# A change to a kernel

A Trainium2 kernel in raw Bass. Each change is traced through the code before it is run; then its result is given, and at the end why.

## The inputs

From the reference program:

~~~python
kernel_name = 'mk_xattn_ffn_d2_seqx_r8_d521d8'
~~~

The reference program's inputs, by name, type and shape:

~~~text
x: float32 [4, 256, 256]
ctx_1024: float32 [4, 256, 128]
L0_xattn_Wq: float32 [128, 128]
L0_xattn_bq: float32 [128]
L0_xattn_Wk: float32 [128, 128]
L0_xattn_bk: float32 [128]
L0_ffn_W0: float32 [1024, 256]
L0_ffn_bias0: float32 [1024]
L0_ffn_W1: float32 [256, 1024]
L0_ffn_bias1: float32 [256]
L1_xattn_in_proj_w: float32 [256, 128]
L1_xattn_conv_w: float32 [256, 1, 4]
L1_xattn_conv_b: float32 [256]
L1_xattn_x_proj_w: float32 [40, 256]
L1_xattn_dt_proj_w: float32 [256, 8]
L1_xattn_dt_proj_b: float32 [256]
L1_xattn_A_log: float32 [256, 16]
L1_xattn_D: float32 [256]
L1_ffn_gate_w: float32 [64, 256]
L1_ffn_gu_w: float32 [64, 128, 256]
L1_ffn_dp_w: float32 [64, 256, 64]
L1_ffn_sh_gate_w: float32 [64, 256]
L1_ffn_sh_up_w: float32 [64, 256]
L1_ffn_sh_down_w: float32 [256, 64]
L1_ffn_sh_gate1_w: float32 [1, 256]
~~~

## The kernel

This version passes the check below. Parts that the changes do not touch are left out, as marked.

~~~python
from contextlib import ExitStack
import concourse.bass as bass
from concourse import mybir
ALU = mybir.AluOpType
ACT = mybir.ActivationFunctionType
F32 = mybir.dt.float32
F32R = mybir.dt.float32r
F16 = mybir.dt.float16
AX_X = mybir.AxisListType.X
P = 128
B, L, D = 4, 256, 256
C = 128
T = B * L
NT = T // P
HALF = 512
F = 1024
FT = F // P
NS = 16
NG = 2
UPB = NS // NG
UNITS = B * UPB
HRING = 4
R = 8
LO = 64
XROWS = LO + R + 2 * NS
NE, NI = 64, 64
NP = NE // 2
TURNS = NP + 1
GW = NE + 1
EPS = 1e-5
LOWEST = -3.0e38
BQ, BK, B0, CB, DB, AL, DD = 0, 1, 2, 10, 12, 14, 46
NCOL = 48
SCAN_B, SCAN_C, SCAN_Y = 4, 5, 7
L0_BANKS = (0, 1, 2, 3, 6)
ACC, GATE, UP, WBC = (0, 1, 2, 3), 4, 5, 6
L0_USES = ([("qk", i) for i in range(4)] + [("xin", 0), ("xin", 1), ("en", 0), ("en", 1)]
           + [("xd", 0), ("dt", 0), ("dt", 1), ("en", 2), ("en", 3), ("xin", 2), ("xin", 3)]
           + [("xt", b) for b in range(B)] + [("xd", 1), ("dt", 2), ("dt", 3)]
           + [("attT", b) for b in range(B)] + [("xm", b) for b in range(B)] + [("x16", b) for b in range(B)]
           + [("up", k) for k in range(FT)] + [("up", FT), ("up", FT + 1), ("dn", 0), ("dn", 1)]
           + [("up", k) for k in range(FT + 2, 2 * FT)] + [("dn", 2), ("dn", 3)]
           + [("yT", 0), ("yT", 1), ("hT", 0), ("hT", 1), ("lg", 0), ("WT", 0), ("sT", 0)]
           + [("yT", 2), ("yT", 3), ("hT", 2), ("hT", 3), ("lg", 1), ("WT", 1), ("sT", 1)])
BANK = {use: L0_BANKS[i % len(L0_BANKS)] for i, use in enumerate(L0_USES)}
BEFORE = {use: L0_USES[i - len(L0_BANKS)] for i, use in enumerate(L0_USES) if i >= len(L0_BANKS)}
def build(nc, x_in, ctx_in, wqk_in, cols_in, inproj_in, conv_in, xproj_in, dtproj_in, w0_in, w1_in, b1_in,
          gate_in, experts_in, wrow, out):
    with ExitStack() as stack:
        def sb(name, shape, dt, at=stack):
            return at.enter_context(nc.sbuf_tensor(name, shape, dt))
        def sem(name):
            return stack.enter_context(nc.semaphore(name))
        PS = stack.enter_context(nc.psum_tensor("PS", [P, 8, HALF], F32))
        X = sb("X", [P, NT, D], F32)
        XN = sb("XN", [P, NT, D], F32)
# ... lines 57 to 65 left out
        XT = sb("XT", [P, 2, T], F32)
        gate = sb("gate", [P, 2, GW], F32)
        sel = sb("sel", [XROWS, 2 * NS, P], F32R)
        xd = sb("xd", [XROWS, T], F32R)
# ... lines 70 to 73 left out
        dtu = sb("dtu", [P, 2, T], F32)
        dA = sb("dA", [P, 2, 2, NG, L], F32)
        H = sb("H", [P, HRING, 2, NG, L], F32)
# ... lines 77 to 79 left out
        w0hi = sb("w0hi", [P, 2, F], F32R, l0)
        w0lo = sb("w0lo", [P, 2, F], F32R, l0)
        w1hi = sb("w1hi", [P, FT, D], F32R, l0)
# ... lines 83 to 93 left out
        attT = sb("attT", [P, B, 2, L], F32, two)
# ... lines 95 to 101 left out
        corr = sb("corr", [P, 4, HALF], F32, three_)
# ... lines 103 to 111 left out
        hid16 = sb("hid16", [P, 4, HALF], F16, l0)
        hid = sb("hid", [P, FT, HALF], F32R, l0)
        l0.close()
        w0raw = silz[:, :, :].rearrange("p t d -> p (t d)")
        w1raw = attT[:, :, :, :].rearrange("p b m l -> p (b m l)")
# ... lines 117 to 145 left out
        moe.close()
        moT = [XN[:, 4 * hf:4 * hf + 4].rearrange("p (h a) d -> p h (a d)", h=2) for hf in range(2)]
        names = """d_ctx d_x d_vec d_prep d_w0 d_w1 d_b1 d_gate d_raw0 d_raw1 d_wr0 d_wr1 d_early d_in d_wrow d_out
            g_ident g_pads g_xp g_id16 g_sel1 g_corr g_diag g_sel4 g_self g_w0 g_w1 g_hid g_zero g_Ch g_gu g_dp g_alo
            v_self v_var0 v_var1 v_var2 v_var3 v_ln0 v_ln1 v_ln2 v_ln3 v_eps v_winc v_w0 v_w1 v_mo v_xt v_mx v_att v_xd v_dtlow
            v_x1 v_r v_x16 v_dt v_ffn v_x2 v_negA v_dBu v_scan v_gated v_x3 v_hT v_lg v_top v_W v_sg v_WT v_sgT
            v_gu v_dp v_act1 v_act2 v_x4
# ... lines 153 to 155 left out
            t_gate t_up2 t_wbc t_down t_moT""".split()
        S = {n: sem(n) for n in names}
        (d_ctx, d_x, d_vec, d_prep, d_w0, d_w1, d_b1, d_gate, d_raw0, d_raw1, d_wr0, d_wr1, d_early, d_in, d_wrow, d_out,
         g_ident, g_pads, g_xp, g_id16, g_sel1, g_corr, g_diag, g_sel4, g_self, g_w0, g_w1, g_hid, g_zero, g_Ch, g_gu, g_dp, g_alo,
         v_self, v_var0, v_var1, v_var2, v_var3, v_ln0, v_ln1, v_ln2, v_ln3, v_eps, v_winc, v_w0, v_w1, v_mo, v_xt, v_mx, v_att, v_xd, v_dtlow,
         v_x1, v_r, v_x16, v_dt, v_ffn, v_x2, v_negA, v_dBu, v_scan, v_gated, v_x3, v_hT, v_lg, v_top, v_W, v_sg, v_WT, v_sgT,
         v_gu, v_dp, v_act1, v_act2, v_x4,
# ... lines 163 to 168 left out
        READ = {"xin": (a_u, 1), "qk": (a_qk, 1), "xd": (v_xd, 1), "dt": (v_r, 1), "xt": (v_xt, 1), "en": (a_ex, 2),
                "attT": (a_attT, 1), "xm": (v_x1, 1), "x16": (v_x16, 1), "up": (a_gelu, 1), "dn": (v_ffn, 1),
                "yT": (v_x3, 1), "hT": (a_hT, 1), "lg": (v_lg, 1), "WT": (v_WT, 1), "sT": (v_sgT, 1)}
        CREDIT, YCREDIT = 4, 2 * HRING
        def plain(ap):
            return ap.bitcast(F32)
        def flat(ap):
            return ap.rearrange("p k g m -> p (k g m)")
        def tok(m):
            return slice(m * HALF, (m + 1) * HALF)
        def bank(name, i):
            return PS[:, BANK[name, i]]
        def lnbuf(i):
            return ys[:, :, :].rearrange("p (c t) l -> p c (t l)", c=2)[:, i % 2, tok(i // 2)]
        def two_tiles(ap):
            return ap.rearrange("p (m l) -> p m l", m=2)
# ... lines 185 to 196 left out
            def load_experts(i, at):
                sp.dma_start(raw[i][:, :], experts_in[bass.ds(at, 1)].rearrange("o p n -> (o p) n")).then_inc(d_raw[i], 16)
            def load_rows(i, at):
                src = wrow[bass.ds(2 * at, 2)].rearrange("e s t -> (e s) t")
                sp.dma_start(plain(wr4[i][:, :]), src).then_inc(d_wr[i], 16)
# ... lines 202 to 214 left out
            def load_turn(i, t):
                sp.wait_ge(g_gu, t - 1)
                sp.wait_ge(g_dp, t - 1)
                load_experts(i, t)
                sp.wait_ge(t_wbc, 2 * t - 2)
                load_rows(i, t)
# ... lines 221 to 229 left out
        def _(pool):
            g = [0]
            def link(ins):
                g[0] += 1
                ins.then_inc(g_self, 1)
                pool.wait_ge(g_self, g[0])
# ... lines 236 to 238 left out
            nc.gpsimd.affine_select(out=ident[:, :], in_=ident[:, :], compare_op=ALU.not_equal, fill=1.0,
                                    base=0, pattern=[[-1, P]], channel_multiplier=1).then_inc(g_ident, 1)
            link(nc.gpsimd.memset(sel1[:, :], 0.0))
            link(nc.gpsimd.affine_select(out=sel1[:, :], in_=sel1[:, :], compare_op=ALU.not_equal, fill=1.0,
                                         base=-R, pattern=[[-1, 2 * NS]], channel_multiplier=1))
            nc.gpsimd.affine_select(out=sel1[:, :], in_=sel1[:, :], compare_op=ALU.not_equal, fill=1.0,
                                    base=-R - LO, pattern=[[-1, 2 * NS]], channel_multiplier=1).then_inc(g_sel1, 1)
            pool.wait_ge(d_prep, 32)
            for at in (0, LO):
                nc.gpsimd.tensor_copy(xproj2[:, :, at:at + R + 2 * NS], xproj[:, :, :]).then_inc(g_xp, 1)
            nc.gpsimd.memset(dA[:, :, :, :, 0:1], 0.0).then_inc(g_zero, 1)
            nc.gpsimd.memset(plain(zero[:, :]), 0.0).then_inc(g_zero, 1)
            pool.wait_ge(g_ident, 1)
            pool.wait_ge(d_vec, 16)
            for c in range(2):
                nc.gpsimd.tensor_scalar(diagD[:, c], ident[:, :], cols[:, DD + c:DD + c + 1], None, ALU.mult).then_inc(g_diag, 1)
            nc.gpsimd.tensor_copy(ident16[:, :], ident[:, :]).then_inc(g_id16, 1)
            def softplus_rest(i):
                hf, c = i // 2, i % 2
                pool.wait_ge(a_e, i + 1)
                e = dtu[:, c, tok(hf)]
                link(nc.gpsimd.tensor_scalar(corr[:, i], e, 1.0, -1.0, ALU.add, ALU.add))
                nc.gpsimd.tensor_tensor(corr[:, i], e, corr[:, i], ALU.subtract).then_inc(g_corr, 1)
            softplus_rest(0)
            softplus_rest(1)
            for ready, rawt, hi, lo, done in ((v_w0, w0raw, w0hi, w0lo, g_w0), (v_w1, w1raw, w1hi, w1lo, g_w1)):
                pool.wait_ge(ready, 1)
                nc.gpsimd.tensor_tensor(lo[:, :, :].rearrange("p k f -> p (k f)"), rawt,
                                        plain(hi[:, :, :]).rearrange("p k f -> p (k f)"), ALU.subtract).then_inc(done, 1)
            pool.sem_inc(g_Ch, CREDIT)
            def times_C(b, j):
                for c in range(2):
                    pool.wait_ge(a_C, UPB * b + (j + 1))
                    pool.wait_ge(v_scan, 2 * UPB * b + (2 * j + c + 1 + CREDIT))
                    nc.gpsimd.tensor_tensor(H[:, j % HRING, c], H[:, j % HRING, c], Csb[:, j % 2],
                                            ALU.mult).then_inc(g_Ch, 1)
            def hidden(ks):
                for k in ks:
                    pool.wait_ge(a_gelu, k + 1)
                    if k >= FT:
                        pool.wait_ge(t_dn, 2)
                    nc.gpsimd.tensor_copy(hid[:, k % FT], hid16[:, k % 4]).then_inc(g_hid, 1)
            after = {5: range(0, 4), 6: range(4, 8), 9: range(8, 10), 10: range(10, 13), 11: range(13, 16)}
            for n in range(UNITS):
                times_C(n // UPB, n % UPB)
                if n == 0:
                    softplus_rest(2)
                    softplus_rest(3)
                hidden(after.get(n, ()))
            pool.wait_ge(v_ffn, 4)
            link(nc.gpsimd.memset(sel4[:, :], 0.0))
            view = sel4[:, :].rearrange("r (e m) -> r e m", e=2)
            for r in range(2):
                link(nc.gpsimd.affine_select(out=view, in_=view, compare_op=ALU.not_equal, fill=1.0, base=-r,
                                             pattern=[[-2, 2], [0, NI]], channel_multiplier=1))
            nc.gpsimd.tensor_copy(sel4r[:, :], sel4[:, :]).then_inc(g_sel4, 1)
            def gu_lo(i, turn):
                pool.wait_ge(v_gu, turn + 1)
                nc.gpsimd.tensor_tensor(flat(gulo[i][:, :, :, :]), raw[i][:, 0:4 * P], plain(flat(guhi[i][:, :, :, :])),
                                        ALU.subtract).then_inc(g_gu, 1)
            def dp_lo(i, turn):
                pool.wait_ge(v_dp, turn + 1)
                nc.gpsimd.tensor_tensor(dplo[i][:, :], raw[i][:, 4 * P:], plain(dphi[i][:, :]), ALU.subtract).then_inc(g_dp, 1)
            def act_lo(m, k, reuse=True):
                pool.wait_ge(a_ahi, k + 1)
                if reuse:
                    pool.wait_ge(t_down, k - 1)
                nc.gpsimd.tensor_tensor(alo[m][:, :], act2[m][:, :], plain(ahi[m][:, :]), ALU.subtract).then_inc(g_alo, 1)
            def turn(i, t, reuse=True, more=True):
                if more:
                    gu_lo(1 - i, t + 1)
                act_lo(0, 2 * t, reuse)
                if more:
                    dp_lo(1 - i, t + 1)
                act_lo(1, 2 * t + 1, reuse)
# ... lines 314 to 322 left out
        def _(act):
            a = [0]
            def link(ins):
                a[0] += 1
                ins.then_inc(a_self, 1)
                act.wait_ge(a_self, a[0])
# ... lines 329 to 331 left out
            def root(i, hf, tiles):
                act.wait_ge(v_var[i], hf + 1)
                nc.scalar.activation(std[:, i, tiles], mv[:, i, tiles, 1], ACT.Sqrt,
                                     bias=cols[:, NCOL:NCOL + 1]).then_inc(a_std[i], 1)
            def silu_u(i):
                hf, c = i // 2, i % 2
                act.wait_ge(t_xin, i + 1)
                nc.scalar.activation(u[:, c, tok(hf)], bank("xin", i), ACT.Silu,
                                     bias=cols[:, CB + c:CB + c + 1]).then_inc(a_u, 1)
            def softplus(hf):
                for c in range(2):
                    i = 2 * hf + c
                    act.wait_ge(v_r, i + 1)
                    link(nc.scalar.activation(dtu[:, c, tok(hf)], dt[:, c, tok(hf)], ACT.Abs))
                    nc.scalar.activation(dtu[:, c, tok(hf)], dtu[:, c, tok(hf)], ACT.Exp, scale=-1.0).then_inc(a_e, 1)
                for c in range(2):
                    i = 2 * hf + c
                    act.wait_ge(a_e, i + 1)
                    nc.scalar.activation(lnbuf(i), dtu[:, c, tok(hf)], ACT.Ln, bias=1.0).then_inc(a_ln, 1)
            def unit(b, j):
                act.wait_ge(t_C, UPB * b + (j + 1))
                act.wait_ge(g_Ch, 2 * UPB * b + (2 * j + 2))
                act.wait_ge(v_scan, 2 * UPB * b + (2 * j + 2))
                nc.scalar.activation(Csb[:, j % 2].rearrange("p n l -> p (n l)"), PS[:, SCAN_C], ACT.Copy).then_inc(a_C, 1)
                for c in range(2):
                    for n in range(NG):
                        s = j * NG + n
                        ins = nc.scalar.activation(dA[:, j % 2, c, n, 1:], dt[:, c, bass.ds(b * L + 1, L - 1)], ACT.Exp,
                                                   scale=negA[:, c, s:s + 1])
                    ins.then_inc(a_dA, 1)
            def take_y(b):
                nc.scalar.activation(ys[:, bass.ds(2 * b, 2), :], two_tiles(PS[:, SCAN_Y]), ACT.Copy).then_inc(a_ys, 1)
            def exp_energy(b):
                act.wait_ge(v_mx, b + 1)
                for m in range(2):
                    nc.scalar.activation(att[:, b, m], bank("en", b)[:, m * L:(m + 1) * L], ACT.Exp,
                                         bias=negmx[:, b, m:m + 1], accum_out=esum[:, b, m:m + 1]).then_inc(a_ex, 1)
            act.wait_ge(g_sel1, 1)
            nc.scalar.activation(sel[:, :, :], sel1[:, :].unsqueeze(2).broadcast_to([XROWS, 2 * NS, P]), ACT.Copy).then_inc(a_sel, 1)
            act.wait_ge(d_vec, 16)
# ... lines 372 to 374 left out
                act.wait_ge(t_qk, i + 1)
                nc.scalar.activation((qT, kT)[i // 2][:, tok(i % 2)], bank("qk", i), ACT.Identity,
                                     bias=cols[:, BQ + i // 2:BQ + i // 2 + 1]).then_inc(a_qk, 1)
            silu_u(0)
            silu_u(1)
            exp_energy(0)
            exp_energy(1)
            softplus(0)
            act.wait_ge(v_eps, 1)
            root(0, 0, slice(0, NT))
            exp_energy(2)
            exp_energy(3)
            act.sem_inc(a_ys, 1)
            act.wait_ge(g_zero, 1)
            act.wait_ge(v_negA, 1)
            act.wait_ge(v_dt, 2)
            unit(0, 0)
            silu_u(2)
            silu_u(3)
            softplus(1)
            unit(0, 1)
            act.wait_ge(g_w1, 1)
            for b in range(B):
                act.wait_ge(t_attT, b + 1)
                nc.scalar.activation(attT[:, b].rearrange("p m l -> p (m l)"), bank("attT", b), ACT.Copy).then_inc(a_attT, 1)
            def gelu(ks):
                for k in ks:
                    act.wait_ge(t_up, k + 1)
                    if k >= 4:
                        act.wait_ge(g_hid, k - 3)
                    nc.scalar.activation(hid16[:, k % 4], bank("up", k), ACT.Gelu,
                                         bias=cols[:, B0 + k % FT:B0 + k % FT + 1]).then_inc(a_gelu, 1)
            def silu_z(hf):
                act.wait_ge(v_ln[2], 4 * hf + 4)
                nc.scalar.activation(silz[:, 4 * hf:4 * hf + 4], XN[:, 4 * hf:4 * hf + 4], ACT.Silu).then_inc(a_silz, 1)
            def transposed(b):
                act.wait_ge(t_hT, b + 1)
                nc.scalar.activation(XT[:, :, b * L:(b + 1) * L], two_tiles(bank("hT", b)), ACT.Copy).then_inc(a_hT, 1)
            def exp_logits(hf):
                act.wait_ge(v_top, hf + 1)
                for t in range(4):
                    nc.scalar.activation(pexp[:, hf, t], logit[:, hf, t, 0:NE], ACT.Exp, bias=nmax[:, hf, t:t + 1]).then_inc(a_pexp, 1)
                nc.scalar.activation(sg[:, hf], logit[:, hf, :, NE], ACT.Exp, scale=-1.0).then_inc(a_sg, 1)
            for n in range(2, UNITS):
                unit(n // UPB, n % UPB)
                if n == 3:
                    root(1, 0, slice(0, NT))
                if n == 5:
                    act.wait_ge(v_dt, 4)
                gelu({5: range(0, 4), 6: range(4, 8), 7: range(8, 10), 10: range(10, 13), 11: range(13, 16)}.get(n, ()))
                if n in (9, 17, 25):
                    act.wait_ge(t_ys, 2 * (n - 1) + YCREDIT)
                    take_y(n // UPB - 1)
                if n == 12:
                    root(2, 0, slice(0, 4))
                    act.wait_ge(g_w0, 1)
                    silu_z(0)
                if n == 15:
# ... lines 433 to 447 left out
            def act_step(m, k, reuse=True):
                act.wait_ge(t_gate, k + 1)
                if reuse:
                    act.wait_ge(v_act2, k - 1)
                nc.scalar.activation(sil[m][:, :], PS[:, GATE], ACT.Silu).then_inc(a_sil, 1)
                act.wait_ge(v_act2, k + 1)
                if reuse:
                    act.wait_ge(t_down, k - 1)
                nc.scalar.activation(ahi[m][:, :], act2[m][:, :], ACT.Copy).then_inc(a_ahi, 1)
# ... lines 457 to 465 left out
        def _(dve):
            v = [0]
            def link(ins):
                v[0] += 1
                ins.then_inc(v_self, 1)
                dve.wait_ge(v_self, v[0])
            def moments(i, tiles):
                for t in tiles:
                    ins = nc.vector.bn_stats(stats[:, i, t], X[:, t])
                link(ins)
                for t in tiles:
                    ins = nc.vector.bn_aggr(mv[:, i, t], stats[:, i, t])
                ins.then_inc(v_var[i], 1)
            def normalise(i, hf, tiles, dst):
                dve.wait_ge(a_std[i], hf + 1)
                t0, t1 = tiles[0], tiles[-1] + 1
                link(nc.vector.reciprocal(rstd[:, i, t0:t1], std[:, i, t0:t1]))
                for t in tiles:
                    nc.vector.tensor_scalar(dst[:, t], X[:, t], mv[:, i, t, 0:1], rstd[:, i, t:t + 1],
                                            ALU.subtract, ALU.mult).then_inc(v_ln[i], 1)
            def take_xd(m):
                dve.wait_ge(t_xd, m + 1)
                nc.vector.tensor_copy(dtlow[:, tok(m)], bank("xd", m)[0:R]).then_inc(v_dtlow, 1)
                link(nc.vector.tensor_copy(xd[:, tok(m)], bank("xd", m)[0:XROWS]))
                nc.vector.tensor_tensor(xd[LO:XROWS, tok(m)], bank("xd", m)[LO:XROWS], plain(xd[LO:XROWS, tok(m)]),
                                        ALU.subtract).then_inc(v_xd, 1)
            def dt_bias(i):
                hf, c = i // 2, i % 2
                dve.wait_ge(t_dt, i + 1)
                nc.vector.tensor_scalar(dt[:, c, tok(hf)], bank("dt", i), cols[:, DB + c:DB + c + 1], None, ALU.add).then_inc(v_r, 1)
            def dt_finish(i):
                hf, c = i // 2, i % 2
                dve.wait_ge(a_ln, i + 1)
                r, e, ln = dt[:, c, tok(hf)], dtu[:, c, tok(hf)], lnbuf(i)
                link(nc.vector.scalar_tensor_tensor(r, r, 0.0, ln, ALU.max, ALU.add))
                dve.wait_ge(g_corr, i + 1)
                link(nc.vector.tensor_tensor(r, r, corr[:, i], ALU.add))
                nc.vector.tensor_tensor(e, r, u[:, c, tok(hf)], ALU.mult).then_inc(v_dt, 1)
            def unit_dBu(b, j):
                dve.wait_ge(t_B, UPB * b + (j + 1))
                dve.wait_ge(t_ys, 2 * UPB * b + (2 * j + 2))
                for c in range(2):
                    nc.vector.tensor_tensor(H[:, j % HRING, c], two_tiles(PS[:, SCAN_B]),
                                            dtu[:, c, bass.ds(b * L, L)].unsqueeze(1).broadcast_to([P, NG, L]),
                                            ALU.mult).then_inc(v_dBu, 1)
            def unit_scan(b, j):
                for c in range(2):
                    dve.wait_ge(v_dBu, 2 * UPB * b + (2 * j + c + 1))
                    dve.wait_ge(a_dA, 2 * UPB * b + (2 * j + c + 1))
                    states = H[:, j % HRING, c].rearrange("p n l -> p (n l)")
                    nc.vector.tensor_tensor_scan(states, dA[:, j % 2, c].rearrange("p n l -> p (n l)"), states,
                                                 0.0, ALU.mult, ALU.add).then_inc(v_scan, 1)
            def add_to_x(name, b, arrived, done):
                dve.wait_ge(arrived, b + 1)
                nc.vector.tensor_tensor(X[:, 2 * b:2 * b + 2], two_tiles(bank(name, b)), X[:, 2 * b:2 * b + 2],
                                        ALU.add).then_inc(done, 1)
            def ffn_out(i):
                dve.wait_ge(t_dn, i + 1)
                nc.vector.tensor_tensor(e16[:, 2 * i:2 * i + 2], two_tiles(bank("dn", i)),
                                        b1[:, :].unsqueeze(1).broadcast_to([P, 2, D]), ALU.add).then_inc(v_ffn, 1)
                dve.wait_ge(v_ffn, i + 1)
                nc.vector.tensor_tensor(X[:, 2 * i:2 * i + 2], e16[:, 2 * i:2 * i + 2], X[:, 2 * i:2 * i + 2],
                                        ALU.add).then_inc(v_x2, 1)
            def gate_y(b):
                dve.wait_ge(a_ys, b + 2)
                dve.wait_ge(a_silz, b // 2 + 1)
                nc.vector.tensor_tensor(ys[:, 2 * b:2 * b + 2], ys[:, 2 * b:2 * b + 2], silz[:, 2 * b:2 * b + 2],
                                        ALU.mult).then_inc(v_gated, 1)
            def row_maxima(b):
                dve.wait_ge(t_en, b + 1)
                link(nc.vector.reduce_max(negmx[:, b], two_tiles(bank("en", b)), AX_X))
                nc.vector.tensor_scalar(negmx[:, b], negmx[:, b], -1.0, None, ALU.mult).then_inc(v_mx, 1)
            nc.vector.memset(cols[:, NCOL:NCOL + 1], EPS).then_inc(v_eps, 1)
            dve.wait_ge(d_in, 32)
            nc.vector.tensor_tensor(winc[:, :, :], taps[:, :, :], inproj[:, :].unsqueeze(1).broadcast_to([P, 4, D]),
                                    ALU.mult).then_inc(v_winc, 1)
            dve.wait_ge(a_A, 1)
            nc.vector.tensor_scalar(negA[:, :, :], negA[:, :, :], -1.0, None, ALU.mult).then_inc(v_negA, 1)
            dve.wait_ge(d_x, 16)
            moments(0, range(NT))
            row_maxima(0)
            row_maxima(1)
            take_xd(0)
            for i in range(2):
                dt_bias(i)
            for landed, rawt, hi, done in ((d_w0, w0raw, w0hi, v_w0), (d_w1, w1raw, w1hi, v_w1)):
                dve.wait_ge(landed, 16)
                nc.vector.tensor_copy(hi[:, :, :].rearrange("p k f -> p (k f)"), rawt).then_inc(done, 1)
            for i in range(2):
                dt_finish(i)
            normalise(0, 0, range(NT), XN)
            row_maxima(2)
            row_maxima(3)
            dve.sem_inc(v_scan, CREDIT)
            unit_dBu(0, 0)
            unit_scan(0, 0)
            for b in range(B):
                dve.wait_ge(t_xt, b + 1)
                nc.vector.tensor_copy(XT[:, :, b * L:(b + 1) * L], two_tiles(bank("xt", b))).then_inc(v_xt, 1)
            take_xd(1)
            for i in range(2, 4):
                dt_bias(i)
            for b in range(B):
                dve.wait_ge(a_ex, 2 * b + 2)
                link(nc.vector.reciprocal(rsum[:, b], esum[:, b]))
                for m in range(2):
                    nc.vector.tensor_scalar(att[:, b, m], att[:, b, m], rsum[:, b, m:m + 1], None, ALU.mult).then_inc(v_att, 1)
            unit_dBu(0, 1)
            unit_scan(0, 1)
            def x3_moments(hf):
                dve.wait_ge(v_x3, 2 * hf + 2)
                moments(3, range(4 * hf, 4 * hf + 4))
            def layernorm_parts(hf):
                for b in range(2 * hf, 2 * hf + 2):
                    dve.wait_ge(a_hT, b + 1)
                    part = slice((b % 2) * L, (b % 2 + 1) * L)
                    src = XT[:, :, b * L:(b + 1) * L]
                    link(nc.vector.tensor_copy(XThi[:, hf, :, part], src))
                    nc.vector.tensor_tensor(XTlo[:, hf, :, part], src, plain(XThi[:, hf, :, part]), ALU.subtract).then_inc(v_hT, 1)
            def choose(hf):
                dve.wait_ge(t_lg, hf + 1)
                nc.vector.tensor_copy(logit[:, hf], bank("lg", hf).rearrange("p (t n) -> p t n", t=4)[:, :, 0:GW]).then_inc(v_lg, 1)
                dve.wait_ge(v_lg, hf + 1)
                for t in range(4):
                    ins = nc.vector.max(top[:, hf, t], logit[:, hf, t, 0:NE])
                link(ins)
                nc.vector.tensor_scalar(nmax[:, hf], top[:, hf, :, 0], -1.0, None, ALU.mult).then_inc(v_top, 1)
                for t in range(4):
                    ins = nc.vector.match_replace(rest[:, t], top[:, hf, t], logit[:, hf, t, 0:NE], LOWEST)
                link(ins)
                link(nc.vector.tensor_tensor(chosen[:, :, :], rest[:, :, :], logit[:, hf, :, 0:NE], ALU.not_equal))
            def weigh(hf):
# ... lines 598 to 610 left out
                nc.vector.tensor_copy(sg4[:, hf, :, 0], plain(sgr[:, hf])).then_inc(v_sg, 1)
                nc.vector.tensor_tensor(sg4[:, hf, :, 1], sg[:, hf], plain(sgr[:, hf]), ALU.subtract).then_inc(v_sg, 1)
            def weights_by_expert(hf):
                dve.wait_ge(t_WT, hf + 1)
                link(nc.vector.tensor_copy(Wst[:, hf], bank("WT", hf)))
                nc.vector.tensor_tensor(Wst[NE:P, hf], bank("WT", hf)[NE:P], plain(Wst[NE:P, hf]), ALU.subtract).then_inc(v_WT, 1)
                dve.wait_ge(t_sT, hf + 1)
                nc.vector.tensor_copy(sgT[:, hf], bank("sT", hf)[0:4]).then_inc(v_sgT, 1)
            for n in range(2, UNITS):
# ... lines 620 to 623 left out
                        add_to_x("xm", b, t_xm, v_x1)
                    dve.wait_ge(v_x1, B)
                    moments(1, range(NT))
                if n == 3:
                    normalise(1, 0, range(NT), XN16)
                    for i in range(2, 4):
                        dt_finish(i)
                if n == 4:
                    for b in range(B):
                        dve.wait_ge(t_x16, b + 1)
                        nc.vector.tensor_copy(XTr[:, :, b * L:(b + 1) * L], two_tiles(bank("x16", b)[:, 0:L].bitcast(F16))).then_inc(v_x16, 1)
                if n == 9:
                    dve.wait_ge(d_b1, 16)
                    ffn_out(0)
                if n == 10:
                    ffn_out(1)
                    dve.wait_ge(v_x2, 2)
                    moments(2, range(0, 4))
                if n == 12:
                    normalise(2, 0, range(0, 4), XN)
                if n == 13:
                    ffn_out(2)
                if n == 14:
                    ffn_out(3)
# ... lines 648 to 685 left out
            def gu_hi(i, t, rounds, reuse=True):
                dve.wait_ge(d_raw[i], 16 * rounds)
                if reuse:
                    dve.wait_ge(t_up2, 2 * t - 2)
                nc.vector.tensor_copy(flat(guhi[i][:, :, :, :]), raw[i][:, 0:4 * P]).then_inc(v_gu, 1)
            def dp_hi(i, t, reuse=True):
                if reuse:
                    dve.wait_ge(t_down, 2 * t - 2)
                nc.vector.tensor_copy(dphi[i][:, :], raw[i][:, 4 * P:]).then_inc(v_dp, 1)
            def activations(m, k, reuse=True):
                dve.wait_ge(a_sil, k + 1)
                dve.wait_ge(t_up2, k + 1)
                nc.vector.tensor_tensor(sil[m][:, :], PS[:, UP], sil[m][:, :], ALU.mult).then_inc(v_act1, 1)
                dve.wait_ge(v_act1, k + 1)
                dve.wait_ge(t_wbc, k + 1)
                if reuse:
                    dve.wait_ge(g_alo, k - 1)
                nc.vector.tensor_tensor(act2[m][:, :], sil[m][:, :], PS[:, WBC], ALU.mult).then_inc(v_act2, 1)
            def turn(i, t, rounds, reuse=True, more=True):
                if more:
                    gu_hi(1 - i, t + 1, rounds, reuse)
                activations(0, 2 * t, reuse)
                if more:
                    dp_hi(1 - i, t + 1, reuse)
                activations(1, 2 * t + 1, reuse)
# ... lines 711 to 724 left out
        def _(pe):
            mm = nc.tensor.matmul
            def into(name, i):
                if (name, i) in BEFORE:
                    was, n = BEFORE[name, i]
                    signal, per = READ[was]
                    pe.wait_ge(signal, per * (n + 1))
                return bank(name, i)
            def transposes(name, i, src, signal):
                dst = into(name, i)
                for k in range(2):
                    for m in range(2):
                        ins = nc.tensor.transpose(dst[:, k * L + m * P:k * L + (m + 1) * P], src(m, k), ident[:, :])
                ins.then_inc(signal, 1)
            def xin(i):
                hf, c = i // 2, i % 2
                dst = two_tiles(into("xin", i))
                for k in range(4):
                    ins = mm(dst, winc[:, k, c * P:(c + 1) * P], ctxT[:, 2 * hf:2 * hf + 2, k:k + L], start=k == 0, stop=k == 3)
                ins.then_inc(t_xin, 1)
            def x_dbl(m):
                pe.wait_ge(a_u, 2 * m + 2)
                dst = into("xd", m)
                for k in range(2):
                    ins = mm(dst[0:XROWS], xproj2[:, k], u[:, k, tok(m)], start=k == 0, stop=k == 1)
                ins.then_inc(t_xd, 1)
            def dt_proj(i):
                hf, c = i // 2, i % 2
                pe.wait_ge(v_dtlow, hf + 1)
                mm(into("dt", i), dtproj[:, c * P:(c + 1) * P], dtlow[:, tok(hf)], start=True, stop=True).then_inc(t_dt, 1)
            def energy(b):
                dst = into("en", b)
                for m in range(2):
                    ins = mm(dst[:, m * L:(m + 1) * L], qT[:, b * L + m * P:b * L + (m + 1) * P],
                             kT[:, b * L:(b + 1) * L], start=True, stop=True)
                ins.then_inc(t_en, 1)
            def att_transposed(b):
                pe.wait_ge(v_att, 2 * b + 2)
                transposes("attT", b, lambda m, n: att[:, b, m, n * P:(n + 1) * P], t_attT)
            def att_out(b):
                pe.wait_ge(a_attT, b + 1)
                dst = into("xm", b)
                for m in range(2):
                    for n in range(2):
                        ins = mm(dst[:, m * L:(m + 1) * L], XT[:, n, b * L + m * P:b * L + (m + 1) * P],
                                 attT[:, b, n], start=n == 0, stop=n == 1)
                ins.then_inc(t_xm, 1)
            def x16(b):
                pe.wait_ge(v_ln[1], 2 * b + 2)
                dst = into("x16", b)[:, 0:L].bitcast(F16)
                for k in range(2):
                    for m in range(2):
                        lo = k * L + m * P
                        ins = nc.tensor.transpose(dst[:, lo:lo + P], XN16[:, 2 * b + m, k * P:(k + 1) * P], ident16[:, :])
                ins.then_inc(t_x16, 1)
            def ffn_up(ks):
                for k in ks:
                    hf, f = k // FT, k % FT
                    dst = into("up", k)
                    for i, w in enumerate((w0hi, w0lo)):
                        for c in range(2):
                            ins = mm(dst, w[:, c, f * P:(f + 1) * P], XTr[:, c, tok(hf)],
                                     start=i + c == 0, stop=i + c == 2)
                    ins.then_inc(t_up, 1)
            def ffn_down(i):
                pe.wait_ge(g_hid, FT * (i // 2 + 1))
                dst = into("dn", i)
                for m in range(2):
                    at = (2 * (i % 2) + m) * P
                    for f in range(FT):
                        for s, w in enumerate((w1hi, w1lo)):
                            ins = mm(dst[:, m * L:(m + 1) * L], hid[:, f, at:at + P], w[:, f],
                                     start=f + s == 0, stop=f + s == FT)
                ins.then_inc(t_dn, 1)
            def spread(b, j, first=False):
                if not first:
                    pe.wait_ge(v_dBu, 2 * UPB * b + 2 * j)
                for n in range(NG):
                    ins = mm(PS[:, SCAN_B, n * L:(n + 1) * L], sel[:, NG * j + n], xd[:, bass.ds(b * L, L)],
                             start=True, stop=True)
                ins.then_inc(t_B, 1)
                if not first:
                    pe.wait_ge(a_C, UPB * b + j)
                for n in range(NG):
                    ins = mm(PS[:, SCAN_C, n * L:(n + 1) * L], sel[:, NS + NG * j + n], xd[:, bass.ds(b * L, L)],
                             start=True, stop=True)
                ins.then_inc(t_C, 1)
            def sum_states(b, j):
                for c in range(2):
                    y = PS[:, SCAN_Y, c * L:(c + 1) * L]
                    if j == 0:
                        pe.wait_ge(a_ys, b + 1)
                        mm(y, diagD[:, c], u[:, c, bass.ds(b * L, L)], start=c == 0, stop=False, skip_group_check=True)
                    pe.wait_ge(g_Ch, 2 * UPB * b + (2 * j + c + 1 + CREDIT))
                    for n in range(NG):
                        ins = mm(y, ident[:, :], H[:, j % HRING, c, n], start=False,
                                 stop=j == UPB - 1 and n == NG - 1, skip_group_check=True)
                    ins.then_inc(t_ys, 1)
            def y_transposed(b):
                pe.wait_ge(v_gated, b + 1)
                transposes("yT", b, lambda c, m: ys[:, 2 * b + c, m * P:(m + 1) * P], t_yT)
            def transposed_layernorm(hf):
                for b in range(2 * hf, 2 * hf + 2):
                    pe.wait_ge(v_ln[3], 2 * b + 2)
                    transposes("hT", b, lambda m, k: XN[:, 2 * b + m, k * P:(k + 1) * P], t_hT)
            def logits(hf):
                pe.wait_ge(d_gate, 16)
                dst = into("lg", hf)
                for t in range(4):
                    pe.wait_ge(a_hT, 2 * hf + t // 2 + 1)
                    at = (4 * hf + t) * P
                    for k in range(2):
                        ins = mm(dst[:, t * P:t * P + GW], XT[:, k, at:at + P], gate[:, k], start=k == 0, stop=k == 1)
                ins.then_inc(t_lg, 1)
            def to_expert_rows(hf):
                dst = into("WT", hf)
                pe.wait_ge(v_W, 2 * hf + 2)
                for t in range(4):
                    ins = nc.tensor.transpose(dst[:, t * P:(t + 1) * P], W2[:, t].rearrange("p s e -> p (s e)"), ident[:, :])
                ins.then_inc(t_WT, 1)
                dst = into("sT", hf)
                pe.wait_ge(v_sg, 2 * hf + 2)
                for t in range(4):
                    ins = nc.tensor.transpose(dst[0:4, t * P:(t + 1) * P], sg4[:, hf, t], ident[:, :])
                ins.then_inc(t_sT, 1)
            pe.sem_inc(t_ys, YCREDIT)
            pe.wait_ge(d_ctx, 32)
            for i in range(4):
                m = i % 2
                mm(two_tiles(into("qk", i)), wqk[:, i // 2], ctxT[:, 2 * m:2 * m + 2, 3:], start=True, stop=True).then_inc(t_qk, 1)
            pe.wait_ge(g_pads, 1)
            pe.wait_ge(v_winc, 1)
            xin(0)
# ... lines 858 to 860 left out
            energy(1)
            pe.wait_ge(g_xp, 2)
            x_dbl(0)
            dt_proj(0)
# ... lines 865 to 867 left out
            pe.wait_ge(a_sel, 1)
            pe.wait_ge(v_xd, 1)
            spread(0, 0, first=True)
            xin(2)
            xin(3)
            pe.wait_ge(g_ident, 1)
            for b in range(B):
                pe.wait_ge(v_ln[0], 2 * b + 2)
                transposes("xt", b, lambda m, k: XN[:, 2 * b + m, k * P:(k + 1) * P], t_xt)
            x_dbl(1)
            dt_proj(2)
            dt_proj(3)
            spread(0, 1)
            for b in range(B):
                att_transposed(b)
            pe.wait_ge(v_xt, B)
            pe.wait_ge(g_diag, 2)
            for n in range(1, UNITS):
                sum_states((n - 1) // UPB, (n - 1) % UPB)
                if n + 1 < UNITS:
                    spread((n + 1) // UPB, (n + 1) % UPB)
                if n == 1:
                    for b in range(B):
                        att_out(b)
                if n == 3:
                    pe.wait_ge(g_id16, 1)
                    for b in range(B):
                        x16(b)
                if n == 4:
                    pe.wait_ge(v_x16, B)
                    pe.wait_ge(g_w0, 1)
                    ffn_up(range(0, 4))
                if n == 5:
# ... lines 901 to 903 left out
                if n == 7:
                    pe.wait_ge(g_w1, 1)
                    ffn_down(0)
                if n == 8:
# ... lines 908 to 932 left out
            def three(out_ap, whi, wlo, xhi, xlo, first, last):
                n = len(xhi)
                for i in range(n):
                    mm(out_ap, whi[i], xhi[i], start=first and i == 0, stop=False)
                    mm(out_ap, whi[i], xlo[i], start=False, stop=False)
                    ins = mm(out_ap, wlo[i], xhi[i], start=False, stop=last and i == n - 1)
                return ins
# ... lines 940 to 952 left out
            def down(i, m, k, t, last=False):
                pe.wait_ge(g_alo, k + 1)
                pe.wait_ge(g_dp, t + 1)
                for o in range(2):
                    ins = three(PS[:, ACC[2 * o + m]], [dphi[i][:, o * P:(o + 1) * P]], [dplo[i][:, o * P:(o + 1) * P]],
                                [ahi[m][:, :]], [alo[m][:, :]], False, last)
                ins.then_inc(t_down, 1)
            def turn(i, t, rounds, next_rounds):
                gate_up(i, 1, 2 * t + 1, t, (d_wr[i], 16 * rounds))
                down(i, 0, 2 * t, t)
                gate_up(1 - i, 0, 2 * t + 2, t + 1, (d_wr[1 - i], 16 * next_rounds))
                down(i, 1, 2 * t + 1, t)
# ... lines 965 to 996 left out
def kernel(x, ctx_1024, L0_xattn_Wq, L0_xattn_bq, L0_xattn_Wk, L0_xattn_bk, L0_ffn_W0, L0_ffn_bias0, L0_ffn_W1,
# ... lines 998 to 1003 left out
    def ktiles(w):
        return w.T.reshape(-1, P, w.shape[0]).transpose(1, 0, 2)
    def per_partition(v):
        return v.reshape(-1, P, *v.shape[1:]).swapaxes(0, 1).reshape(P, -1)
# ... lines 1008 to 1031 left out
    for name, v in a.items():
        v = np.ascontiguousarray(v)
        arrays["in_" + name] = v
        args.append(nc.dram_tensor("in_" + name, v.shape, mybir.dt.from_np(v.dtype), kind="ExternalInput").ap())
    wrow = nc.dram_tensor("wrow", (NE + 2, 2, T), F32, kind="Internal").ap()
    out = nc.dram_tensor("out_0", (T, D), F32, kind="ExternalOutput").ap()
# ... lines 1038 to 1041 left out
~~~

## The check

Each version is built for the chip and then run in the instruction-level simulator with its race detector on. The run must end, and the outputs must be finite and agree with the reference within bounds. A version can fail by a data race, a semaphore race, a deadlock, NaN or inf, wrong values, a read of memory that it has not written, or a refusal by the build. The simulator fills memory that was never written with NaN and refuses most reads of bytes that still belong to an earlier tile.

## Change 1, to the kernel above

~~~diff
--- before.py
+++ after.py
@@ -35,9 +35,9 @@
 L0_BANKS = (0, 1, 2, 3, 6)
 ACC, GATE, UP, WBC = (0, 1, 2, 3), 4, 5, 6
 L0_USES = ([("qk", i) for i in range(4)] + [("xin", 0), ("xin", 1), ("en", 0), ("en", 1)]
-           + [("xd", 0), ("dt", 0), ("dt", 1), ("en", 2), ("en", 3), ("xin", 2), ("xin", 3)]
-           + [("xt", b) for b in range(B)] + [("xd", 1), ("dt", 2), ("dt", 3)]
-           + [("attT", b) for b in range(B)] + [("xm", b) for b in range(B)] + [("x16", b) for b in range(B)]
+           + [("xd", 0), ("dt", 0), ("dt", 1), ("en", 2), ("en", 3)]
+           + [("xt", b) for b in range(B)] + [("attT", b) for b in range(B)] + [("xin", 2), ("xin", 3)]
+           + [("xm", b) for b in range(B)] + [("xd", 1), ("dt", 2), ("dt", 3)] + [("x16", b) for b in range(B)]
            + [("up", k) for k in range(FT)] + [("up", FT), ("up", FT + 1), ("dn", 0), ("dn", 1)]
            + [("up", k) for k in range(FT + 2, 2 * FT)] + [("dn", 2), ("dn", 3)]
            + [("yT", 0), ("yT", 1), ("hT", 0), ("hT", 1), ("lg", 0), ("WT", 0), ("sT", 0)]
@@ -146,7 +146,7 @@
         moe.close()
         moT = [XN[:, 4 * hf:4 * hf + 4].rearrange("p (h a) d -> p h (a d)", h=2) for hf in range(2)]
         names = """d_ctx d_x d_vec d_prep d_w0 d_w1 d_b1 d_gate d_raw0 d_raw1 d_wr0 d_wr1 d_early d_in d_wrow d_out
-            g_ident g_pads g_xp g_id16 g_sel1 g_corr g_diag g_sel4 g_self g_w0 g_w1 g_hid g_zero g_Ch g_gu g_dp g_alo
+            g_ident g_pads g_xp g_id16 g_sel1 g_diag g_sel4 g_self g_w0 g_w1 v_hid g_zero g_Ch g_gu g_dp g_alo
             v_self v_var0 v_var1 v_var2 v_var3 v_ln0 v_ln1 v_ln2 v_ln3 v_eps v_winc v_w0 v_w1 v_mo v_xt v_mx v_att v_xd v_dtlow
             v_x1 v_r v_x16 v_dt v_ffn v_x2 v_negA v_dBu v_scan v_gated v_x3 v_hT v_lg v_top v_W v_sg v_WT v_sgT
             v_gu v_dp v_act1 v_act2 v_x4
@@ -156,7 +156,7 @@
             t_gate t_up2 t_wbc t_down t_moT""".split()
         S = {n: sem(n) for n in names}
         (d_ctx, d_x, d_vec, d_prep, d_w0, d_w1, d_b1, d_gate, d_raw0, d_raw1, d_wr0, d_wr1, d_early, d_in, d_wrow, d_out,
-         g_ident, g_pads, g_xp, g_id16, g_sel1, g_corr, g_diag, g_sel4, g_self, g_w0, g_w1, g_hid, g_zero, g_Ch, g_gu, g_dp, g_alo,
+         g_ident, g_pads, g_xp, g_id16, g_sel1, g_diag, g_sel4, g_self, g_w0, g_w1, v_hid, g_zero, g_Ch, g_gu, g_dp, g_alo,
          v_self, v_var0, v_var1, v_var2, v_var3, v_ln0, v_ln1, v_ln2, v_ln3, v_eps, v_winc, v_w0, v_w1, v_mo, v_xt, v_mx, v_att, v_xd, v_dtlow,
          v_x1, v_r, v_x16, v_dt, v_ffn, v_x2, v_negA, v_dBu, v_scan, v_gated, v_x3, v_hT, v_lg, v_top, v_W, v_sg, v_WT, v_sgT,
          v_gu, v_dp, v_act1, v_act2, v_x4,
@@ -253,14 +253,6 @@
             for c in range(2):
                 nc.gpsimd.tensor_scalar(diagD[:, c], ident[:, :], cols[:, DD + c:DD + c + 1], None, ALU.mult).then_inc(g_diag, 1)
             nc.gpsimd.tensor_copy(ident16[:, :], ident[:, :]).then_inc(g_id16, 1)
-            def softplus_rest(i):
-                hf, c = i // 2, i % 2
-                pool.wait_ge(a_e, i + 1)
-                e = dtu[:, c, tok(hf)]
-                link(nc.gpsimd.tensor_scalar(corr[:, i], e, 1.0, -1.0, ALU.add, ALU.add))
-                nc.gpsimd.tensor_tensor(corr[:, i], e, corr[:, i], ALU.subtract).then_inc(g_corr, 1)
-            softplus_rest(0)
-            softplus_rest(1)
             for ready, rawt, hi, lo, done in ((v_w0, w0raw, w0hi, w0lo, g_w0), (v_w1, w1raw, w1hi, w1lo, g_w1)):
                 pool.wait_ge(ready, 1)
                 nc.gpsimd.tensor_tensor(lo[:, :, :].rearrange("p k f -> p (k f)"), rawt,
@@ -272,19 +264,8 @@
                     pool.wait_ge(v_scan, 2 * UPB * b + (2 * j + c + 1 + CREDIT))
                     nc.gpsimd.tensor_tensor(H[:, j % HRING, c], H[:, j % HRING, c], Csb[:, j % 2],
                                             ALU.mult).then_inc(g_Ch, 1)
-            def hidden(ks):
-                for k in ks:
-                    pool.wait_ge(a_gelu, k + 1)
-                    if k >= FT:
-                        pool.wait_ge(t_dn, 2)
-                    nc.gpsimd.tensor_copy(hid[:, k % FT], hid16[:, k % 4]).then_inc(g_hid, 1)
-            after = {5: range(0, 4), 6: range(4, 8), 9: range(8, 10), 10: range(10, 13), 11: range(13, 16)}
             for n in range(UNITS):
                 times_C(n // UPB, n % UPB)
-                if n == 0:
-                    softplus_rest(2)
-                    softplus_rest(3)
-                hidden(after.get(n, ()))
             pool.wait_ge(v_ffn, 4)
             link(nc.gpsimd.memset(sel4[:, :], 0.0))
             view = sel4[:, :].rearrange("r (e m) -> r e m", e=2)
@@ -375,23 +356,20 @@
                 act.wait_ge(t_qk, i + 1)
                 nc.scalar.activation((qT, kT)[i // 2][:, tok(i % 2)], bank("qk", i), ACT.Identity,
                                      bias=cols[:, BQ + i // 2:BQ + i // 2 + 1]).then_inc(a_qk, 1)
+            act.wait_ge(v_eps, 1)
+            root(0, 0, slice(0, NT))
             silu_u(0)
             silu_u(1)
             exp_energy(0)
             exp_energy(1)
             softplus(0)
-            act.wait_ge(v_eps, 1)
-            root(0, 0, slice(0, NT))
-            exp_energy(2)
-            exp_energy(3)
             act.sem_inc(a_ys, 1)
             act.wait_ge(g_zero, 1)
             act.wait_ge(v_negA, 1)
             act.wait_ge(v_dt, 2)
             unit(0, 0)
-            silu_u(2)
-            silu_u(3)
-            softplus(1)
+            exp_energy(2)
+            exp_energy(3)
             unit(0, 1)
             act.wait_ge(g_w1, 1)
             for b in range(B):
@@ -401,12 +379,14 @@
                 for k in ks:
                     act.wait_ge(t_up, k + 1)
                     if k >= 4:
-                        act.wait_ge(g_hid, k - 3)
+                        act.wait_ge(v_hid, k - 3)
                     nc.scalar.activation(hid16[:, k % 4], bank("up", k), ACT.Gelu,
                                          bias=cols[:, B0 + k % FT:B0 + k % FT + 1]).then_inc(a_gelu, 1)
             def silu_z(hf):
                 act.wait_ge(v_ln[2], 4 * hf + 4)
                 nc.scalar.activation(silz[:, 4 * hf:4 * hf + 4], XN[:, 4 * hf:4 * hf + 4], ACT.Silu).then_inc(a_silz, 1)
+            silu_u(2)
+            silu_u(3)
             def transposed(b):
                 act.wait_ge(t_hT, b + 1)
                 nc.scalar.activation(XT[:, :, b * L:(b + 1) * L], two_tiles(bank("hT", b)), ACT.Copy).then_inc(a_hT, 1)
@@ -419,6 +399,8 @@
                 unit(n // UPB, n % UPB)
                 if n == 3:
                     root(1, 0, slice(0, NT))
+                if n == 4:
+                    softplus(1)
                 if n == 5:
                     act.wait_ge(v_dt, 4)
                 gelu({5: range(0, 4), 6: range(4, 8), 7: range(8, 10), 10: range(10, 13), 11: range(13, 16)}.get(n, ()))
@@ -493,12 +475,16 @@
                 hf, c = i // 2, i % 2
                 dve.wait_ge(t_dt, i + 1)
                 nc.vector.tensor_scalar(dt[:, c, tok(hf)], bank("dt", i), cols[:, DB + c:DB + c + 1], None, ALU.add).then_inc(v_r, 1)
+            def softplus_rest(i):
+                dve.wait_ge(a_e, i + 1)
+                e = dtu[:, i % 2, tok(i // 2)]
+                link(nc.vector.tensor_scalar(corr[:, i], e, 1.0, -1.0, ALU.add, ALU.add))
+                link(nc.vector.tensor_tensor(corr[:, i], e, corr[:, i], ALU.subtract))
             def dt_finish(i):
                 hf, c = i // 2, i % 2
                 dve.wait_ge(a_ln, i + 1)
                 r, e, ln = dt[:, c, tok(hf)], dtu[:, c, tok(hf)], lnbuf(i)
                 link(nc.vector.scalar_tensor_tensor(r, r, 0.0, ln, ALU.max, ALU.add))
-                dve.wait_ge(g_corr, i + 1)
                 link(nc.vector.tensor_tensor(r, r, corr[:, i], ALU.add))
                 nc.vector.tensor_tensor(e, r, u[:, c, tok(hf)], ALU.mult).then_inc(v_dt, 1)
             def unit_dBu(b, j):
@@ -526,6 +512,12 @@
                 dve.wait_ge(v_ffn, i + 1)
                 nc.vector.tensor_tensor(X[:, 2 * i:2 * i + 2], e16[:, 2 * i:2 * i + 2], X[:, 2 * i:2 * i + 2],
                                         ALU.add).then_inc(v_x2, 1)
+            def hidden(ks):
+                for k in ks:
+                    dve.wait_ge(a_gelu, k + 1)
+                    if k >= FT:
+                        dve.wait_ge(t_dn, 2)
+                    nc.vector.tensor_copy(hid[:, k % FT], hid16[:, k % 4]).then_inc(v_hid, 1)
             def gate_y(b):
                 dve.wait_ge(a_ys, b + 2)
                 dve.wait_ge(a_silz, b // 2 + 1)
@@ -543,34 +535,35 @@
             nc.vector.tensor_scalar(negA[:, :, :], negA[:, :, :], -1.0, None, ALU.mult).then_inc(v_negA, 1)
             dve.wait_ge(d_x, 16)
             moments(0, range(NT))
+            normalise(0, 0, range(NT), XN)
+            def weights_hi(landed, rawt, hi, done):
+                dve.wait_ge(landed, 16)
+                nc.vector.tensor_copy(hi[:, :, :].rearrange("p k f -> p (k f)"), rawt).then_inc(done, 1)
+            weights_hi(d_w0, w0raw, w0hi, v_w0)
             row_maxima(0)
             row_maxima(1)
+            weights_hi(d_w1, w1raw, w1hi, v_w1)
             take_xd(0)
             for i in range(2):
                 dt_bias(i)
-            for landed, rawt, hi, done in ((d_w0, w0raw, w0hi, v_w0), (d_w1, w1raw, w1hi, v_w1)):
-                dve.wait_ge(landed, 16)
-                nc.vector.tensor_copy(hi[:, :, :].rearrange("p k f -> p (k f)"), rawt).then_inc(done, 1)
+            row_maxima(2)
+            row_maxima(3)
+            for i in range(2):
+                softplus_rest(i)
             for i in range(2):
                 dt_finish(i)
-            normalise(0, 0, range(NT), XN)
-            row_maxima(2)
-            row_maxima(3)
             dve.sem_inc(v_scan, CREDIT)
             unit_dBu(0, 0)
-            unit_scan(0, 0)
             for b in range(B):
                 dve.wait_ge(t_xt, b + 1)
                 nc.vector.tensor_copy(XT[:, :, b * L:(b + 1) * L], two_tiles(bank("xt", b))).then_inc(v_xt, 1)
-            take_xd(1)
-            for i in range(2, 4):
-                dt_bias(i)
+            unit_scan(0, 0)
+            unit_dBu(0, 1)
             for b in range(B):
                 dve.wait_ge(a_ex, 2 * b + 2)
                 link(nc.vector.reciprocal(rsum[:, b], esum[:, b]))
                 for m in range(2):
                     nc.vector.tensor_scalar(att[:, b, m], att[:, b, m], rsum[:, b, m:m + 1], None, ALU.mult).then_inc(v_att, 1)
-            unit_dBu(0, 1)
             unit_scan(0, 1)
             def x3_moments(hf):
                 dve.wait_ge(v_x3, 2 * hf + 2)
@@ -624,24 +617,32 @@
                         add_to_x("xm", b, t_xm, v_x1)
                     dve.wait_ge(v_x1, B)
                     moments(1, range(NT))
+                    take_xd(1)
                 if n == 3:
                     normalise(1, 0, range(NT), XN16)
+                    for i in range(2, 4):
+                        dt_bias(i)
+                if n == 5:
+                    for i in range(2, 4):
+                        softplus_rest(i)
                     for i in range(2, 4):
                         dt_finish(i)
                 if n == 4:
                     for b in range(B):
                         dve.wait_ge(t_x16, b + 1)
                         nc.vector.tensor_copy(XTr[:, :, b * L:(b + 1) * L], two_tiles(bank("x16", b)[:, 0:L].bitcast(F16))).then_inc(v_x16, 1)
-                if n == 9:
+                hidden({5: range(0, 2), 6: range(2, 6), 7: range(6, 8), 8: range(8, 10), 9: range(10, 12),
+                        10: range(12, 14), 11: range(14, 16)}.get(n, ()))
+                if n == 8:
                     dve.wait_ge(d_b1, 16)
                     ffn_out(0)
-                if n == 10:
+                if n == 9:
                     ffn_out(1)
                     dve.wait_ge(v_x2, 2)
                     moments(2, range(0, 4))
                 if n == 12:
                     normalise(2, 0, range(0, 4), XN)
-                if n == 13:
+                if n == 12:
                     ffn_out(2)
                 if n == 14:
                     ffn_out(3)
@@ -787,7 +788,7 @@
                                      start=i + c == 0, stop=i + c == 2)
                     ins.then_inc(t_up, 1)
             def ffn_down(i):
-                pe.wait_ge(g_hid, FT * (i // 2 + 1))
+                pe.wait_ge(v_hid, FT * (i // 2 + 1))
                 dst = into("dn", i)
                 for m in range(2):
                     at = (2 * (i % 2) + m) * P
@@ -868,18 +869,15 @@
             pe.wait_ge(a_sel, 1)
             pe.wait_ge(v_xd, 1)
             spread(0, 0, first=True)
-            xin(2)
-            xin(3)
             pe.wait_ge(g_ident, 1)
             for b in range(B):
                 pe.wait_ge(v_ln[0], 2 * b + 2)
                 transposes("xt", b, lambda m, k: XN[:, 2 * b + m, k * P:(k + 1) * P], t_xt)
-            x_dbl(1)
-            dt_proj(2)
-            dt_proj(3)
             spread(0, 1)
             for b in range(B):
                 att_transposed(b)
+            xin(2)
+            xin(3)
             pe.wait_ge(v_xt, B)
             pe.wait_ge(g_diag, 2)
             for n in range(1, UNITS):
@@ -889,6 +887,10 @@
                 if n == 1:
                     for b in range(B):
                         att_out(b)
+                if n == 2:
+                    x_dbl(1)
+                    dt_proj(2)
+                    dt_proj(3)
                 if n == 3:
                     pe.wait_ge(g_id16, 1)
                     for b in range(B):
~~~

### Trace

1. The hunks, in order.
- `L0_USES`: xin2, xin3 move behind attT, and xd1, dt2, dt3 behind xm. The banks of uses 13 to 29 change.
- Names: `g_corr` goes, `g_hid` becomes `v_hid`.
- Pool: `softplus_rest` (corr, dtu) and `hidden` (hid16 to hid) are removed.
- Scalar: `root(0)` moves ahead of `silu_u(0)`. `exp_energy(2)`, `exp_energy(3)` follow `unit(0, 0)`. `silu_u(2)`, `silu_u(3)` follow attT. `softplus(1)` moves to n == 4. `gelu` waits on `v_hid`.
- Vector: `softplus_rest` and `hidden` are added. The prologue is reordered: normalise(0), weights_hi, row maxima, dt_finish, unit_dBu. `take_xd(1)` goes to n == 2, dt_bias(2,3) to n == 3, dt_finish(2,3) to n == 5. `ffn_out(0)`, `ffn_out(1)`, `ffn_out(2)` move one step earlier.
- PE: `ffn_down` waits on `v_hid`. xin2, xin3 follow att_transposed. x_dbl(1), dt_proj(2), dt_proj(3) go to n == 2.

2. Bank table. The new indices are qk 0-3, xin0 4, xin1 5, en0 6, en1 7, xd0 8, dt0 9, dt1 10, en2 11, en3 12, xt 13-16, attT 17-20, xin2 21, xin3 22, xm 23-26, xd1 27, dt2 28, dt3 29, x16 30-33, up0 34. The total before x16 is still 30, so later uses keep their banks. The visible PE issue order matches: xt, attT, xin2, xin3, xm, xd1, dt2, dt3, x16.

3. Does xt3 (index 16) close a cycle? Its predecessor is en2, so PE waits `a_ex` >= 6, which `exp_energy(2)` supplies. That call now follows `unit(0, 0)`, which needs `t_C` 1, `g_Ch` 2 (credit 4), `v_scan` 2 (credit 4) and `v_dt` 2. Vector gives `v_dt` 2 and the `v_scan` credit before it waits for `t_xt`. Row maxima 2 and 3 also come earlier on Vector. Their energies need `a_ex` 2 and 4, which scalar supplies before `softplus(0)`. No cycle here.

4. The early root: `root(0, 0, ...)` waits `v_eps` and `v_var[0]` 1, which `moments(0, range(NT))` gives before anything that needs `a_u`. `normalise(0, ...)` then waits `a_std[0]` 1, signalled by that root. The first wide writes of XN land in a buffer of its own. This place holds.

5. Middle of the bank chain. attT0 waits `a_ex` 8; attT1..3 wait `v_xt` 1..3; xin2 waits `v_xt` 4; xin3 waits `a_attT` 1. xm3 waits `a_u` 3 and xd1 waits `a_u` 4, both from silu_u(2), silu_u(3) after attT. dt2 and dt3 wait `v_x1` 1 and 2; x16(2) waits `v_xd` 2; x16(3) waits `v_r` 3; up0 waits `v_r` 4. Vector provides these at n = 2 and n = 3, ahead of its wait for `t_x16` at n = 4. `softplus(1)` at n == 4 needs `v_r` 4, given at n == 3. The printed lines show no cycle.

6. Removed waits: with the Pool `softplus_rest` go its `a_e` waits and the `g_corr` wait in `dt_finish`. The new one has `dve.wait_ge(a_e, i + 1)` and links both instructions on `v_self`, so `corr[:, i]` is complete before `link(nc.vector.tensor_tensor(r, r, corr[:, i], ALU.add))`. dtu is overwritten only after `a_ln`. Its reader in softplus_rest was linked too. The operands are SBUF fp32 on Vector, which is legal. The allocation lines that place corr against XTr are left out, so nothing rests on that.

7. What does Vector have between the end of dt_finish(1) and its first reader? Before the change, `dt_finish(1)` was followed by `normalise(0, 0, range(NT), XN)`, whose `link(nc.vector.reciprocal(...))` waits for completion of an instruction behind the dtu write. Two `row_maxima` links followed. After the change the sequence is:
- `nc.vector.tensor_tensor(e, r, u[:, c, tok(hf)], ALU.mult).then_inc(v_dt, 1)`, with e = `dtu[:, 1, 0:512]`
- `dve.sem_inc(v_scan, CREDIT)`
- `dve.wait_ge(t_B, 1)` and `dve.wait_ge(t_ys, 2)`
- unit_dBu c = 0, reading `dtu[:, 0, 0:256]`
- unit_dBu c = 1, reading `dtu[:, 1, 0:256]`.

8. Is c = 0 ordered? Its dtu slice was written by dt_finish(0). dt_finish(1) then runs two linked instructions on the same queue, and their completion follows that write. c = 0 is ordered.

9. Is c = 1 ordered? The write signals only `v_dt`, raising it to 2, and Vector never waits on `v_dt`. `t_ys` >= 2 is met by `pe.sem_inc(t_ys, YCREDIT)`, which is 8 from the start. `t_B` 1 comes from `spread(0, 0, first=True)`, whose printed waits are `a_sel` and `v_xd` 1. `v_xd` 1 was signalled by take_xd(0), well before dt_finish. Three PE lines ahead of it are left out, but the energies and dt projections that belong there need `a_ex`, `a_u` and `v_dtlow`, none of which descends from `v_dt`. `sem_inc` waits for nothing and follows no completion that Vector observes.

10. Does queue order close it? The Trainium skill (VectorE, on the DRAIN) says that the pipeline flush does not make a same-engine read-after-write safe and that a semaphore is wanted. It also records that one intervening Vector op removed the stale read on silicon, and c = 0 is such an op. The values may therefore be right. The check, however, looks for ordering. This kernel waits in just such cases: `unit_scan` waits `v_dBu` 2j+c+1 for c = 0 with the c = 1 write between, scalar's Ln waits `a_e` i+1 with an Exp between, and `moments(1)` waits `v_x1`. The pair in step 9 is a read-after-write on dtu with no completion wait.

11. Other dtu readers: `unit_dBu(0, 1)` comes after unit_scan(0, 0), which waits `v_dBu` 2, behind the write in order. dt_finish(2), dt_finish(3) at n == 5 are read from n = 16 on, after many waits. Only the first unit is exposed.

12. hidden against gelu. At n = 6, gelu 4..7 need `v_hid` 1..4. Vector has given 2 at n = 5 and gives 3 to 6 at n = 6 as `a_gelu` rises. At n = 8, hidden(8) waits `t_dn` 2. The n == 8 PE lines are partly left out, though ffn_down(0) is at n == 7. At n = 9, hidden(10), hidden(11) need `a_gelu` 11 and 12, which scalar gives at its n = 10. unit 10 there needs `t_C` 11 (PE n = 9, `v_dBu` 20, already given if the unit comes first) and `v_scan` 22 = 4 + 18, also given. Whether up 10 and 11 are issued by PE n = 9 lies in omitted lines. If they came only at n = 10, behind spread(11) and its `v_dBu` 22, a hang would follow. That stays open and would come much later.

13. Weighing. The unordered dtu pair stands on every schedule and occurs in the first unit. The possible hang around n = 9 is later and rests on unseen lines. The forecast is a data race reported between dt_finish(1)'s write of `dtu[:, 1]` and the c = 1 read in `unit_dBu(0, 0)`. The main doubt is whether the detector counts the same-engine distance as enough.

Verdict before the run: it fails with a data race (chance of passing: 21 in 100).

### Result

The version failed with a data race.

~~~text
RaceCondition: Single-core race (core 0)
READ(dtu) without proper synchronization with prior op WRITE(dtu) which is DVE instruction #53, but this READ is only synchronized with DVE instructions through #52.
Prior Instruction I-1005 : DVE TensorTensor wait:S[v_self]>=15 out=[dt.float32@dtu_set+1024:[[2048, 128], [1, 512]]] in=[dt.float32@dt_set+1024:[[2048, 128], [1, 512]], dt.float32@u_set+1024:[[2048, 128], [1, 512]]] op=AluOpType.mult  update:S[v_dt]++1
Current Instruction I-1010 : DVE TensorTensor out=[dt.float32@H_set+512:[[4096, 128], [1, 512]]] in=[dt.float32@PS_set+2048:[[4096, 128], [1, 512]], dt.float32@dtu_set+1024:[[2048, 128], [0, 2], [1, 256]]] op=AluOpType.mult  update:S[v_dBu]++1
~~~

## Trying a fix

Step 9 found it: instruction #53, I-1005, is `dt_finish(1)` writing `dtu` at +1024, and I-1010 is the c = 1 read in `unit_dBu(0, 0)`, synchronised through #52 only. Vector has to wait for `v_dt` 2; placed before the credit, one wait covers both reads.

~~~diff
--- before.py
+++ after.py
@@ -553,4 +553,5 @@
             for i in range(2):
                 dt_finish(i)
+            dve.wait_ge(v_dt, 2)
             dve.sem_inc(v_scan, CREDIT)
             unit_dBu(0, 0)
~~~

Both increments of `v_dt` come from instructions already queued on Vector, so the wait cannot hang, and increments 3 and 4 follow it. It orders the c = 1 read behind the write. The risks are faults that the early stop hid: `corr` written at n == 5, where left-out lines may place `XTr`, and `hidden` at n == 9, which needs up 10 and 11 from PE by its n = 9. The one-step lag of `gelu` makes that likely. Chance of passing: 75 in 100.

The patched version passed the check.

The pass confirms that a Vector wait for `v_dt` 2 closes the race, in the simulator and not on a chip. The patch cures the fault. The c = 0 multiply now also waits for a write that it does not read, which is the only order beyond need; scalar waits for `v_dt` 2 before `unit(0, 0)` anyway. The forecast's risks over `corr` and up 10 and 11 rested on left-out lines, and neither showed as a fault.

## Why change 1 failed

The rule behind the message: a Vector read of what an earlier Vector instruction wrote needs an observed completion of that write or of a later Vector compute instruction, or an explicit drain between the two, and queue order alone does not count. Before the change, the links in `normalise(0, 0, range(NT), XN)` and in the last two row maxima supplied it.

On a chip harm is unlikely: the Trainium skill (VectorE, on the DRAIN) measured that one intervening Vector op removes the stale read, and the c = 0 multiply intervenes.

The trace in hindsight. The forecast of the trace was right. Steps 7 to 9 decided it, and step 8 correctly spared c = 0. Step 1 is false in "The banks of uses 13 to 29 change": attT moves from indices 22-25 to 17-20, a shift of 5 in a ring of 5, so its banks stay. Nothing rested on it. The doubt in step 13, whether the detector counts the same-engine distance as enough, is settled: it does not. The possible hang in step 12 rested on left-out lines; the patched version keeps that schedule and ends, so it was no fault. Step 9 partly inferred the left-out PE lines, and the message bears it out. Step 6 left the placement of `corr` open on unseen lines; the patched version passes with it unchanged.

To carry over. When blocks are reordered on one Vector queue, check every read of an earlier Vector result for a wait that covers that write's completion; the link inside a moved, unrelated block may have been the only one.
